# A change to a kernel

A Trainium2 kernel in Tile. Each change is traced through the code before it is run; then its result is given, and at the end why.

## The kernel

This version passes the check below. Parts that the changes do not touch are left out, as marked.

~~~python
from contextlib import ExitStack
from types import SimpleNamespace
import concourse.bass as bass
import concourse.tile as tile
from concourse import mybir
from concourse.masks import make_identity
from concourse._compat import with_exitstack
F32 = mybir.dt.float32
F16 = mybir.dt.float16
BF16 = mybir.dt.bfloat16
I32 = mybir.dt.int32
AF = mybir.ActivationFunctionType
ALU = mybir.AluOpType
AX = mybir.AxisListType
PSUM = bass.MemoryType.PSUM
DRAM = bass.MemoryType.DRAM
P = 128
# ... lines 18 to 22 left out
NP = 125
# ... lines 24 to 30 left out
TPG = 3
SLOT = 4
SW = 132
ROWW = SLOT * SW
SX = AD + 1
GSB = 12
RB = 6
RS = 4
def plan():
    global NBLK, TF, LEFT, NT, NG, R, REG, CAP, TOFF, MID, ROWS, ST
    NBLK = NN // NB
# ... lines 42 to 44 left out
    NG = -(-NT // TPG)
    R = (TPG * P + NBLK * (SLOT - 1)) // SLOT
    ROWS = NG * R
    assert ROWS < 65536
    row = lambda ng: ng * (TPG * P / NBLK + (SLOT - 1) / 2) / SLOT
    room = lambda ng: row(ng) + 3 * (ng * TPG * P / NBLK) ** 0.5 / SLOT
    g = max((i for i in range(1, NG) if room(i) <= 3 * P), default=1)
    REG = [(0, g), (g, NG)]
    CAP = [-(-int(room(g1 - g0)) // P) for g0, g1 in REG]
    TOFF = [0, CAP[0]]
    ST = sum(CAP)
    MID = [(g1 - g0) * R // 512 * 256 for g0, g1 in REG]
# ... lines 57 to 66 left out
):
    nc = tc.nc
    cp = ctx.enter_context(tc.tile_pool(name="cp", bufs=1))
    dram = ctx.enter_context(tc.tile_pool(name="dram", bufs=1, space=DRAM))
# ... lines 71 to 74 left out
    blk = dram.tile([ROWS + P * max(CAP), ROWW], F16, name="blk")
    starts = cp.tile([1, 2, NBLK], I32, name="starts")
    okr = cp.tile([P, NBLK, ST], F32, name="okr")
    ntots = cp.tile([P, 2, NBLK], F32, name="ntots")
    over = cp.tile([1, 1 + 2 * NBLK], I32, name="over")
    extra = dram.tile([NBLK, NP, NJ, SX], F32, name="extra")
    W = {}
    def weights(ps):
        return prepare(tc, cp, ident, ps, W, W_down, b_down, W_fusion, b_fusion, W_up, b_up,
                       sW1, sb1, sW2, sb2, sW3, sb3, eW1, eb1, eW2, eb2, eW3, eb3, gW, gb)
    edge_phase(tc, ident, ident16, blk, starts, okr, ntots, over, extra, src, edge, W_time, b_time, weights)
    overflow(tc, blk, starts, ntots, over, extra)
    node_phase(tc, ctx, cp, ident, ident16, blk, starts, okr, extra, x, W, out)
PE, VE, AC, GP, SY = "tensor", "vector", "scalar", "gpsimd", "sync"
SEEN = {PE: 200, VE: 140, AC: 170, GP: 140, SY: 0, None: 200}
LOG = None
ROOM = dict(ptrn=2, pmm=2, pnm=2, pd=1, oh2=28)
def schedule(streams, room, later):
    clock = dict.fromkeys((PE, VE, AC, GP, SY), 0)
    done = {}
    slots = {n: [0] * k for n, k in room.items()}
    turn = dict.fromkeys(room, 0)
    held = {}
    live = []
    def after(t, of, eng):
        return t + (0 if of == eng == PE else SEEN[of])
    def pull(s):
        while True:
            step = next(s.steps, None)
            if step is not None:
# ... lines 105 to 111 left out
    for make, blocks, price, lag, span in streams:
        s = SimpleNamespace(name=make.__name__, make=make, blocks=blocks, price=price, lag=lag, span=span,
                            at=-1, spent=0, steps=iter(()), ready=(0, None))
        live.append(s)
        pull(s)
    while live:
        can = []
        for s in live:
            eng, price, o = s.step
            at = clock[eng]
            if not o.get("free") and s.ready[1]:
                at = max(at, after(*s.ready, eng))
            needs = [done.get(k) for k in o.get("needs", ()) if k[1] >= 0]
            for k in o.get("takes", ()):
                needs.append((slots[k][turn[k]], None) if slots[k][turn[k]] is not None else None)
            if None not in needs:
                price = s.price[s.at] if isinstance(s.price, list) else s.price
                can.append((max([at] + [after(*d, eng) for d in needs]), s.lag + s.span * (s.at + s.spent / price), s))
        assert can, [(s.name, s.at, s.step) for s in live]
        first, _, s = min(can, key=lambda c: c[0])
        at, _, s = min((c for c in can if c[0] <= first + later and c[2].step[0] == s.step[0]), key=lambda c: c[1])
        eng, price, o = s.step
        end = at + price
        if LOG is not None:
# ... lines 136 to 144 stand in the diff
            held.setdefault((s.name, k), []).append(turn[k])
            slots[k][turn[k]] = None
            turn[k] = (turn[k] + 1) % room[k]
        for k in o.get("frees", ()):
            slots[k][held[o.get("of", s.name), k].pop(0)] = end
        pull(s)
def edge_phase(tc, ident, ident16, blk, starts, okr, ntots, over, extra, src, edge, W_time, b_time, weights):
    nc = tc.nc
    NBK = NBLK
    MT = GSB * TPG
    with ExitStack() as es:
        ec = es.enter_context(tc.tile_pool(name="ec", bufs=1))
        def iota(name, shape, pattern, base=0, cm=0, dt=F32):
            t = ec.tile(shape, dt, name=name)
# ... lines 159 to 161 left out
        nt3 = NG * TPG
        rp = es.enter_context(tc.tile_pool(name="rp", bufs=1))
        rps = es.enter_context(tc.tile_pool(name="rps", bufs=1, space=PSUM))
        ptr_ = es.enter_context(tc.tile_pool(name="e_tr", bufs=1, space=PSUM))
        ptp = es.enter_context(tc.tile_pool(name="e_t", bufs=2, space=PSUM))
        prt = es.enter_context(tc.tile_pool(name="e_rt", bufs=2, space=PSUM))
        ep = es.enter_context(tc.tile_pool(name="ep", bufs=2))
        eo = es.enter_context(tc.tile_pool(name="eo", bufs=6))
        room = dict(rps=1, tr=1, tp=2, rtp=2, oh=6, rt=3)
        batches = [(c, ga, min(GSB, g1 - ga), k) for c, (g0, g1) in enumerate(REG)
                   for k, ga in enumerate(range(g0, g1, GSB))]
        NBT = len(batches)
        tiles = []
        for c, ga, ng, k in batches:
            n = min((ga + ng) * TPG, NT) - ga * TPG
            tiles.append((ga * TPG, n, min(ga * TPG + n, TF) - ga * TPG))
        first1 = sum(1 for b in batches if b[0] == 0)
        lid16 = ec.tile([P, nt3], F16, name="lid16")
        nind = [ec.tile([P, sum(1 for b in batches if b[0] == c), NBK, MT], F16, name=f"nind{c}")
                for c in range(2)]
        bases, tots, BASE, XIs = [], [], [], []
        CH_B = 7
        idsq = {}
        def ids_load(c, u):
            mine = [i for i, b in enumerate(batches) if b[0] == c][u:u + CH_B]
            t0 = tiles[mine[0]][0]
            w = (batches[mine[-1]][1] + batches[mine[-1]][2]) * TPG - t0
            ids = rp.tile([P, CH_B * MT], I32, name="ids", bufs=2)
            z = min(w, TF - t0)
            if z < w:
                nc.gpsimd.memset(ids[:, z:w], NN)
                if LEFT:
                    nc.sync.dma_start(ids[:LEFT, z:z + 1], src[TF * P:].rearrange("(p o) -> p o", o=1))
            nc.sync.dma_start(ids[:, :z], src[:TF * P].rearrange("(p t) -> p t", t=TF)[:, t0:t0 + z])
            idsq[c, u] = ids, t0, w, mine
        ids_load(0, 0)
        aq = {}
        def fetch(b):
            t0, n, nf = tiles[b]
            yield SY, 3000, dict(needs=[("split", b - 2)], gives=("a", b), late=1500)
            a = ep.tile([P, MT, ED], F32, name="a")
            nc.sync.dma_start(a[:, :nf, :],
                              edge[:TF * P, :].rearrange("(p t) c -> p t c", t=TF)[:, t0:t0 + nf, :])
# ... lines 205 to 214 left out
        iotaM = iota("iotaM", [P, NBK, MT], [[1, NBK], [0, MT]], dt=F16)
# ... lines 216 to 219 left out
        ones16 = ec.tile([P, P], F16, name="ones16")
        nc.vector.memset(ones16, 1.0)
# ... lines 222 to 224 left out
        allb = ec.tile([P, 1], F32, name="allb")
        def early():
            nc.vector.tensor_scalar(UB32, q32f, pcol, None, op0=ALU.is_gt)
            nc.vector.tensor_scalar(allb, pcol, float(NBK), None, op0=ALU.is_lt)
            nc.vector.tensor_scalar(UB32, UB32, allb, None, op0=ALU.mult)
# ... lines 230 to 240 left out
        Z3 = ec.tile([P, NBK, TPG], BF16, name="Z3")
        Zf = ec.tile([P, NBK], F32, name="Zf")
        Zt = ec.tile([P, NBK], F32, name="Zt")
        def features_ready():
            yield VE, 100
            nc.vector.tensor_scalar_mul(btf, btf, SCT)
            yield VE, 135
            nc.vector.tensor_copy(bth, btf)
            yield VE, 100
            nc.vector.tensor_sub(bth[32:64], btf[32:64], bth[32:64])
            yield VE, 200
            nc.vector.tensor_copy(bt8, bth[:, None, :].to_broadcast([P, 8, AD]))
            yield PE, 400, dict(takes=["rps"])
            wps = rps.tile([P, 512], F32, name="rps")
            for q in range(4):
                nc.tensor.matmul(wps[32 * q:32 * q + 32, :AD], wt_nat, ident[:AD, :AD], start=True, stop=True,
                                 tile_position=(0, 32 * q))
            yield VE, 130, dict(frees=["rps"])
            nc.vector.tensor_scalar_mul(wtf, wps[:, :AD], SCT)
            yield VE, 100
            nc.vector.tensor_copy(wth, wtf)
            for q in range(4):
                r = slice(32 * q, 32 * q + 32)
                yield VE, 100
                nc.vector.tensor_copy(wb[r, 0, q // 2, :], wth[r, :])
                if q % 2 == 0:
                    yield VE, 100
                    nc.vector.tensor_sub(wb[r, 1, q // 2, :], wtf[r, :], wth[r, :])
            yield VE, 135, dict(gives=("weights", 0))
            nc.vector.tensor_scalar(nid16, ident, -1.0, None, op0=ALU.mult)
        def ranks_ready():
            yield VE, 200
            nc.vector.tensor_scalar(St, rowi, pcol, -1.0, op0=ALU.is_gt, op1=ALU.mult)
            yield VE, 200
            nc.vector.scalar_tensor_tensor(NU, ident, -float(1 << 26), St, op0=ALU.mult, op1=ALU.add)
            yield VE, 110
            nc.vector.tensor_scalar(Zf, rowi[:, :NBK], pcol, 131072.0, op0=ALU.is_equal, op1=ALU.mult)
            for q, w in ((1, 512.0), (2, 4.0)):
                yield VE, 140
                nc.vector.tensor_scalar(Zt, rowi[:, :NBK], float(32 * q), pcol, op0=ALU.add, op1=ALU.is_equal)
                yield VE, 140
                nc.vector.scalar_tensor_tensor(Zf, Zt, w, Zf, op0=ALU.mult, op1=ALU.add)
            yield VE, 150, dict(gives=("ranks", 0))
            nc.vector.tensor_copy(Z3, Zf[:, :, None].to_broadcast([P, NBK, TPG]))
        def count(c):
            g0, g1 = REG[c]
            ng = g1 - g0
            cnt = rp.tile([P, ng], F16, name="cnt")
            nc.gpsimd.memset(cnt, float(P * TPG))
            for u in range(0, nind[c].shape[1], CH_B):
                if (c, u) not in idsq:
                    yield SY, 500, dict(needs=[("found", c, u - 2 * CH_B)] if u >= 2 * CH_B else [], gives=("ids", c, u), late=2500)
                    ids_load(c, u)
                    yield VE, 180, dict(needs=[("ids", c, u)])
                else:
                    yield VE, 180
                ids, t0, w, mine = idsq.pop((c, u))
                bi = rp.tile([P, CH_B * MT], I32, name="bi")[:, :w]
                bf = rp.tile([P, CH_B * MT], F32, name="bf")[:, :w]
                lf = rp.tile([P, CH_B * MT], F32, name="lf")[:, :w]
                idf = rp.tile([P, CH_B * MT], F32, name="idf")[:, :w]
                b16 = rp.tile([P, CH_B * MT], F16, name="b16", bufs=2)
                nc.vector.tensor_copy(idf, ids[:, :w])
                yield VE, 180
                nc.vector.tensor_scalar(bi, idf, 1.0 / NB, -0.499, op0=ALU.mult, op1=ALU.add)
                yield VE, 180
                nc.vector.tensor_copy(bf, bi)
                yield VE, 300
                nc.vector.scalar_tensor_tensor(lf, bf, -float(NB), idf, op0=ALU.mult, op1=ALU.add)
                cr = idf
                yield VE, 180
# ... lines 312 to 345 stand in the diff
            yield VE, wide // 2 + 30
            nc.vector.tensor_copy(mf, mi)
            m16 = cnt
            yield VE, wide // 2 + 30
            nc.vector.tensor_copy(m16, mf)
            yield PE, ng // 2, dict(takes=["rps"])
            lps = rps.tile([P, 512], F32, name="rps")[:, :ng]
            nc.tensor.matmul(lps, UB16, m16, start=True, stop=True)
            yield AC, wide, dict(frees=["rps"])
            Lf = rp.tile([P, ng], F32, name="Lf")
            nc.scalar.copy(Lf, lps)
            sc = [rp.tile([P, ng], F32, name=f"sc{i}") for i in range(2)]
            cur, k, d = mf, 0, 1
            while d < ng:
                nxt = sc[k]
                yield VE, wide, dict(free=d == 1)
                nc.vector.tensor_add(nxt[:, d:], cur[:, d:], cur[:, :ng - d])
                yield VE, 70 + d // 2, dict(free=True)
# ... lines 364 to 366 left out
            tot = ec.tile([P, 1], F32, name=f"tot{c}")
            nc.vector.tensor_copy(tot, cur[:, ng - 1:ng])
            yield PE, 60, dict(takes=["rps"])
            bps = rps.tile([P, 512], F32, name="rps")[:, :1]
            nc.tensor.matmul(bps, UB32, tot, start=True, stop=True)
            pl = sc[k]
            yield VE, wide, dict(free=True)
            nc.vector.tensor_sub(pl, cur, mf)
            base = ec.tile([P, 1], F32, name=f"base{c}")
            yield VE, 70, dict(frees=["rps"])
            nc.vector.tensor_copy(base, bps)
            B16 = ec.tile([P, ng], F16, name=f"BASE{c}")
            nc.vector.memset(B16, 0.0)
            yield VE, 110
            nc.vector.tensor_copy(B16[64:96], Lf[64:96])
            Dt = Lf
            yield VE, wide
            nc.vector.scalar_tensor_tensor(Dt, pl, base, Lf, op0=ALU.add, op1=ALU.subtract)
            Di = mi
            yield VE, wide // 2 + 30
            nc.vector.tensor_copy(Di, Dt)
            Dq = mi
# ... lines 389 to 417 stand in the diff
            yield VE, wide // 2 + 30, dict(gives=("empties", c))
            nc.vector.tensor_scalar(XI, XI, tsb, None, op0=ALU.add)
            XIs.append(XI)
        def places():
            for c in range(2):
                g0 = REG[c][0]
                yield PE, 60, dict(takes=["rps"], needs=[("counted", 1)])
                ps = rps.tile([P, 512], F32, name="rps")
                nc.tensor.matmul(ps[:, :NBK], bases[c][:NBK, 0:1].to_broadcast([NBK, P]), ident[:NBK, :NBK],
                                 start=True, stop=True)
                yield VE, 100, dict(frees=["rps"])
                nc.vector.tensor_scalar_add(starts[:, c, :], ps[0:1, :NBK], float(g0 * R))
                yield PE, 60, dict(takes=["rps"])
                ps = rps.tile([P, 512], F32, name="rps")
                nc.tensor.matmul(ps[:, :NBK], tots[c][:NBK, 0:1].to_broadcast([NBK, P]), ident[:NBK, :NBK],
                                 start=True, stop=True)
                yield VE, 100, dict(frees=["rps"])
                nc.vector.tensor_copy(ntots[:, c, :], ps[:, :NBK])
                kf = rp.tile([P, NBK, CAP[c]], F32, name="sc0")
                nc.gpsimd.iota(kf, pattern=[[0, NBK], [1, CAP[c]]], base=0, channel_multiplier=CAP[c],
                               allow_small_or_imprecise_dtypes=True)
# ... lines 439 to 451 stand in the diff
            nc.vector.tensor_reduce(over[:, 0:1], over[:, 1:], axis=AX.X, op=ALU.max)
        def fills():
            zr = rp.tile([P, max(ROWW, 2 * NJ * SX)], F16, name="Lf")
            nc.gpsimd.memset(zr, 0.0)
            pad = max(CAP)
            yield SY, 500
            nc.sync.dma_start(blk[ROWS:, :].rearrange("(k p) w -> p k w", p=P),
                              zr[:, None, :ROWW].to_broadcast([P, pad, ROWW]))
            yield SY, 500
            zx = zr.bitcast(F32)[:NP, :NJ * SX]
            nc.sync.dma_start(extra.rearrange("b p j c -> p b (j c)"),
                              zx[:, None, :].to_broadcast([NP, NBK, NJ * SX]))
        pk = iota("pk", [P, GSB, TPG], [[0, GSB], [P, TPG]], cm=1)
        pkf = pk.rearrange("p g t -> p (g t)")
        iotaR = iota("iotaR", [P, SLOT, R], [[1, SLOT], [SLOT, R]], dt=F16)
        st = [{} for _ in batches]
        def begin(b):
            t0, n, _ = tiles[b]
            s = st[b]
            yield GP, 160, dict(needs=[("sorted", b - 2)])
            s["pay"] = ep.tile([P, MT, SW], F16, name="pay")
            nc.gpsimd.memset(s["pay"][:, :n, 128:129], 1.0)
            c, _, _, k = batches[b]
            yield GP, 240, dict(needs=[("lid", c, k // CH_B * CH_B)], gives=("pay", b))
            nc.gpsimd.tensor_copy(s["pay"][:, :n, 129:130], lid16[:, t0:t0 + n, None])
        def split(b):
# ... lines 478 to 487 stand in the diff
            t0, n, _ = tiles[b]
            ne = n + n % 2
            s = st[b]
            for q0 in range(0, ne, 16):
                k = min(16, ne - q0) // 2
                yield PE, 53 * k, dict(needs=[("split", b)], takes=["tr"], free=True)
                tr = ptr_.tile([P, 8, P], F16, name="tr")
                for q in range(k):
                    nc.tensor.transpose(tr[:, q, :], s["ah"][:, q0 + 2 * q:q0 + 2 * q + 2].rearrange("p a h c -> p (a h c)"),
                                        ident16)
                if q0 == 0:
                    s["aT"] = []
                yield AC, 50 + 107 * k, dict(needs=[("multiplied", b - 2)], frees=["tr"],
                                             gives=("turned", b) if q0 + 16 >= ne else ("turned", b, q0))
                if q0 == 0:
                    s["aT"] = ep.tile([P, MT // 2, P], F16, name="aT")
                nc.scalar.copy(s["aT"][:, q0 // 2:q0 // 2 + k, :], tr[:, :k, :])
        def features(b):
            t0, n, _ = tiles[b]
            ne = n + n % 2
            s = st[b]
            for q0 in range(0, ne, 8):
                w8 = min(8, ne - q0)
                wn = min(8, n - q0)
                q16 = q0 // 16 * 16
                yield PE, 80 * w8, dict(needs=[("turned", b) if q16 + 16 >= ne else ("turned", b, q16), ("weights", 0)],
                                        takes=["tp"], free=True, gives=("multiplied", b) if q0 + 8 >= ne else None)
                tp = ptp.tile([P, 8, AD], F32, name="tp")
                aT = s["aT"]
                nc.tensor.matmul(tp[:, :w8, :].rearrange("p a c -> p (a c)"), ones16,
# ... lines 518 to 523 left out
                yield AC, 50 + 54 * wn, dict(needs=[("pay", b)])
                pay = s["pay"]
                nc.scalar.activation(pay[:, q0:q0 + wn, 0:AD], tp[:, :wn], AF.Relu, scale=BELOW)
                yield PE, 27 * wn
                nc.tensor.matmul(tp[:, :wn, :], nid16, pay[:, q0:q0 + wn, 0:AD], start=False, stop=True,
                                 skip_group_check=True)
                yield AC, 50 + 54 * wn, dict(frees=["tp"], gives=("featured", b, q0 // 8))
                nc.scalar.activation(pay[:, q0:q0 + wn, AD:2 * AD], tp[:, :wn], AF.Relu)
        def where(b):
            c, ga, ngb, kb = batches[b]
            g0 = REG[c][0]
            t0, n, _ = tiles[b]
            st_ = st[b]
            V = ep.tile([P, MT], F32, name="V")
            for r0 in range(0, ngb, RB):
                rg = min(RB, ngb - r0)
                k = rg * TPG
                s = r0 * TPG
                yield PE, 190 * k // 18 * 2 + 31 * rg, dict(needs=[("counted", c), ("ranks", 0)], takes=["rps"], free=True)
                ind = nind[c][:, kb]
                ps = rps.tile([P, 512], F32, name="rps")[:, :NBK * RB * TPG].rearrange("p (b k) -> p b k", b=NBK)[:, :, :k]
                p4 = ps.rearrange("p b (g t) -> p b g t", t=TPG)
                i4 = ind[:, :, s:s + k].rearrange("p b (g t) -> p b g t", t=TPG)
                nc.tensor.matmul(ps, NU, ind[:, :, s:s + k], start=True, stop=False)
                for j in range(TPG - 1):
                    for jj in range(j + 1, TPG):
                        nc.tensor.matmul(p4[:, :, :, jj], neg16, i4[:, :, :, j], start=False, stop=False)
                for g in range(rg):
                    i = ga + r0 + g - g0
                    nc.tensor.matmul(p4[:, :, g, :], BASE[c][:, i:i + 1].to_broadcast([P, P]), Z3,
                                     start=False, stop=(g == rg - 1))
                nk = min(k, n - s)
                yield VE, 60 + 26 * nk, dict(frees=["rps"])
                nc.vector.tensor_reduce(V[:, s:s + nk], ps.rearrange("p b k -> p k b")[:, :nk, :], axis=AX.X, op=ALU.max)
            vi = ep.tile([P, MT], I32, name="vi")
            wi = ep.tile([P, MT], I32, name="wi")
            di = ep.tile([P, MT], I32, name="di")
            hi_ = ep.tile([P, MT], I32, name="hi_")
            lo_ = ep.tile([P, MT], I32, name="lo_")
# ... lines 563 to 567 left out
            yield VE, 88, dict(needs=[("spread", b - 2)], gives=("qf", b))
            qf = st_["qf"] = ep.tile([P, MT], F32, name="qf")
            nc.vector.tensor_copy(qf[:, s], wi[:, s])
            yield VE, 88, dict(free=True)
            nc.vector.tensor_scalar(wi[:, s], wi[:, s], 2, None, op0=ALU.logical_shift_right)
            yield VE, 88, dict(free=True)
            nc.vector.tensor_scalar(di[:, s], vi[:, s], 9, None, op0=ALU.arith_shift_right)
            yield VE, 106
            nc.vector.scalar_tensor_tensor(di[:, s], wi[:, s], float(g0 * R + MID[c]), di[:, s], op0=ALU.add, op1=ALU.add)
# ... lines 577 to 580 left out
            yield GP, 240, dict(needs=[("pay", b)])
            pay = st_["pay"]
            nc.gpsimd.tensor_copy(pay[:, s, 130], hi_[:, s])
            yield GP, 240, dict(gives=("placed", b), free=True)
            nc.gpsimd.tensor_copy(pay[:, s, 131], lo_[:, s])
        def groups(b):
            c, ga, ngb, _ = batches[b]
            for g in range(ga, ga + ngb):
                ts = [t for t in range(g * TPG, (g + 1) * TPG) if t < NT]
                yield g, ts, [P if t < TF else LEFT for t in ts]
        def spread(b):
            t0 = tiles[b][0]
            s = st[b]
            for g, ts, kp in groups(b):
                for i, t in enumerate(ts):
                    yield VE, 248, dict(needs=[("qf", b)], takes=["oh"], free=True,
                                        gives=("spread", b) if t == t0 + tiles[b][1] - 1 else ("oh", b, t))
                    if t == t0:
                        s["oh"] = {}
                    s["oh"][t] = oh = eo.tile([P, SLOT, R], F16, name="oh")
                    nc.vector.tensor_scalar(oh[:kp[i]], iotaR[:kp[i]], s["qf"][:kp[i], t - t0:t - t0 + 1], None,
                                            op0=ALU.is_equal)
        def sort(b):
            t0, n, _ = tiles[b]
            s = st[b]
            s["ps"] = {}
            for g, ts, kp in groups(b):
                last = g == batches[b][1] + batches[b][2] - 1
                for i, t in enumerate(ts):
                    yield PE, 55 * SLOT, dict(
                        needs=[("spread", b) if t == t0 + n - 1 else ("oh", b, t), ("featured", b, (t - t0) // 8), ("placed", b)],
                        takes=["rtp"] if i == 0 else [], frees=["oh"], of="spread",
                        gives=("sorted", b) if last and i == len(ts) - 1 else ("rows", b, g) if i == len(ts) - 1 else None)
                    if i == 0:
                        ps = s["ps"][g] = prt.tile([P, 2, 512], F32, name="rtp")
                    oh = s["oh"].pop(t)
                    for sl in range(SLOT):
                        nc.tensor.matmul(ps[:R, sl // 2, (sl % 2) * SW:(sl % 2 + 1) * SW],
                                         oh[:kp[i], sl, :], s["pay"][:kp[i], t - t0, :],
                                         start=(i == 0 and sl % 2 == 0),
                                         stop=(i == len(ts) - 1 and sl % 2 == 1), skip_group_check=True)
        def leave(b):
            c, ga, ngb, _ = batches[b]
            g0 = REG[c][0]
            s = st[b]
            for r0 in range(ga, ga + ngb, RS):
# ... lines 627 to 640 stand in the diff
                nc.vector.scalar_tensor_tensor(ox[:R, :w], rt[:R, :w, 128], 1.0, XIs[c][:R, r0 - g0:r0 + w - g0],
                                               op0=ALU.subtract, op1=ALU.mult)
# ... lines 643 to 670 stand in the diff
    def split(hi, lo, src, n):
        yield AC, 100 + int(0.83 * n)
        nc.scalar.activation(hi, src, AF.Copy, scale=SC)
        yield VE, 70 + int(1.05 * n)
        nc.vector.scalar_tensor_tensor(lo, src, SC, hi, op0=ALU.mult, op1=ALU.subtract)
    w1 = cp.tile([P, 2, 2, 768], F16, name="w1")
    w2 = cp.tile([P, 2, 2, P], F16, name="w2")
    ew2 = cp.tile([P, 2, 4, AD], F16, name="ew2")
    w3 = cp.tile([P, 2, 3, CH], F16, name="w3")
    wg = cp.tile([P, 2, 2, 4], F16, name="wg")
    wd = cp.tile([P, 2, 2, AD], F16, name="wd")
    wf = cp.tile([P, 2, 2 * AD], F16, name="wf")
    wu = cp.tile([P, 2, CH], F16, name="wu")
# ... lines 684 to 690 left out
    with tc.tile_pool(name="wp", bufs=1) as wp:
        def ld(*dmas):
            t = wp.tile([P, 512], F32, name="ld1", bufs=2)
# ... lines 694 to 698 left out
        def transposed(hi, lo, t, n, m):
            yield PE, 210, dict(takes=["rps"])
            ps = wps.tile([P, 512], F32, name="rps")[:, :P]
            nc.tensor.transpose(ps[:, :n], t, ident[:n, :n])
            w = wp.tile([P, P], F32, name="wtmp")
            yield VE, 200, dict(frees=["rps"])
            nc.vector.tensor_copy(w[:, :n], ps[:, :n])
            yield from split(hi, lo, w[:, :n], n)
        jobs = []
        for k in range(2):
            r = slice(k * P, (k + 1) * P)
            jobs.append((((lambda t: t[:, :256], sW1[r, :]),),
                         lambda t, k=k: split(w1[:, 0, k, :256], w1[:, 1, k, :256], t[:, :256], 256)))
            jobs.append((((parts(512, 4), eW1[:, r, :].rearrange("e p c -> p e c")),),
                         lambda t, k=k: split(w1[:, 0, k, 256:], w1[:, 1, k, 256:], t, 512)))
        jobs.append((((parts(2 * P, 2), sW2.rearrange("(k p) c -> p k c", p=P)),),
                     lambda t: split(w2[:, 0], w2[:, 1], parts(2 * P, 2)(t), 256)))
        jobs.append((((parts(4 * AD, 4), eW2.rearrange("e p c -> p e c")),),
                     lambda t: split(ew2[:, 0], ew2[:, 1], parts(4 * AD, 4)(t), 256)))
        jobs.append((((lambda t: t[:, :CH], sW3),), lambda t: split(w3[:, 0, 0, :], w3[:, 1, 0, :], t[:, :CH], 256)))
        jobs.append((((parts(512, 2), eW3.rearrange("(q e) p c -> (e p) q c", q=2)),),
                     lambda t: split(w3[:, 0, 1:, :], w3[:, 1, 1:, :], parts(512, 2)(t), 512)))
        jobs.append((((parts(8, 2), gW.rearrange("(k p) c -> p k c", p=P)),),
                     lambda t: split(wg[:, 0], wg[:, 1], parts(8, 2)(t), 8)))
        def down(t):
            for k in range(2):
                yield from transposed(wd[:, 0, k, :], wd[:, 1, k, :], t[:AD, k * P:(k + 1) * P], AD, P)
        def fusion(t):
            yield from transposed(wf[:, 0, :], wf[:, 1, :], t[:, :P], P, P)
        def up(t):
            for k in range(2):
                c = slice(k * P, (k + 1) * P)
                yield from transposed(wu[:, 0, c], wu[:, 1, c], parts(2 * P, 2)(t)[:, k, :], P, P)
# ... lines 732 to 737 left out
        row = lambda v: v.rearrange("(o c) -> o c", o=1)
        def bias_rows(dst, srcs, width, low):
            f = wp.tile([P, 512], F32, name="ld1", bufs=2)[:, :width]
            nc.gpsimd.memset(f, 0.0)
            for r, s in srcs:
                nc.sync.dma_start(f[r:r + s.shape[0], :], s)
            def rest(_):
                lo = wp.tile([P, CH], F16, name="blo")[:, :width]
                yield from split(dst, lo, f, width)
                yield VE, 100
                nc.vector.tensor_copy(dst[low, :], lo[low, :])
            return rest
        jobs.append((lambda: bias_rows(bd2, [(0, row(b_down)), (32, row(b_down))], AD, slice(32, 64)), None))
        jobs.append((lambda: bias_rows(bg2, [(0, row(gb)), (32, row(gb))], 4, slice(32, 64)), None))
        jobs.append((lambda: bias_rows(b14, [(0, eb3), (4, row(sb3)), (32, eb3), (64, eb3), (68, row(sb3))], CH,
                                       slice(64, 96)), None))
        ahead = []
        for i in range(len(jobs) + 1):
            if i < len(jobs):
                what, use = jobs[i]
                yield SY, 500, dict(free=i == 0, gives=("w", i), late=2500)
                if use is None:
                    use, t = what(), None
                else:
                    t = ld(*what)
                ahead.append((use, t))
            if i > 0:
                use, t = ahead.pop(0)
# ... lines 766 to 768 left out
                yield from g
# ... lines 770 to 784 left out
        for q in range(2):
            ci = wp.tile([P, 2, AD], F32, name="ci")
# ... lines 787 to 789 left out
            yield VE, 200, dict(free=True)
            nc.vector.tensor_scalar(s1, cf, pi, None, op0=ALU.is_equal)
            yield VE, 200, dict(free=True)
# ... lines 793 to 797 left out
def overflow(tc, blk, starts, ntots, over, extra):
    nc = tc.nc
    most = nc.values_load(over[0:1, 0:1], min_val=0, max_val=ROWS // P)
    with tc.If(most > 0):
        with tc.tile_pool(name="ov", bufs=1) as op, tc.tile_pool(name="ovp", bufs=1, space=PSUM) as opp:
# ... lines 803 to 806 left out
            for c in range(2):
                nc.gpsimd.iota(first[:, c:c + 1], pattern=[[0, 1]], base=P * CAP[c], channel_multiplier=1,
# ... lines 809 to 813 left out
            lid = op.tile([P, SLOT], F32, name="lid")
            e = op.tile([P, ROWW], F16, name="e")
            oh = op.tile([P, NJ, P], F16, name="oh")
            with tc.For_i(0, NBLK, 1) as b:
                nc.vector.memset(acc, 0.0)
                for c in range(2):
                    n = nc.values_load(over[0:1, bass.ds(b + (1 + c * NBLK), 1)], min_val=0, max_val=ROWS // P)
                    v = nc.values_load(starts[0:1, c, bass.ds(b, 1)], engines=[mybir.EngineType.SP],
                                       min_val=0, max_val=ROWS)
                    nc.vector.tensor_copy(own, ntots[:, c, bass.ds(b, 1)])
                    nc.vector.tensor_copy(pos, first[:, c:c + 1])
                    with tc.For_i(0, n, 1) as k:
                        at = nc.s_assert_within(v + (k * P + P * CAP[c]), 0, blk.shape[0] - P)
# ... lines 827 to 829 left out
                        nc.vector.tensor_scalar_add(pos, pos, float(P))
                        nc.vector.tensor_scalar(lid, e.rearrange("p (s c) -> p s c", s=SLOT)[:, :, 129], ok, None,
                                                op0=ALU.mult)
                        for sl in range(SLOT):
                            nc.vector.tensor_scalar(oh, col, lid[:, sl:sl + 1], None, op0=ALU.is_equal)
# ... lines 835 to 843 left out
def node_phase(tc, ctx, cp, ident, ident16, blk, starts, okr, extra, x, W, out):
    nc = tc.nc
    w1, w2, ew2, w3, wg, wd, wf, wu = (W[n] for n in "w1 w2 ew2 w3 wg wd wf wu".split())
    bd2, bg2, b14, bup, bcol, ones2, sel = (W[n] for n in "bd2 bg2 b14 bup bcol ones2 sel".split())
    np_ = ctx.enter_context(tc.tile_pool(name="np_", bufs=1))
# ... lines 849 to 871 left out
    io = ctx.enter_context(tc.tile_pool(name="io", bufs=2))
    sb = ctx.enter_context(tc.tile_pool(name="sb", bufs=2))
    sm = ctx.enter_context(tc.tile_pool(name="sm", bufs=2))
    ptr_ = ctx.enter_context(tc.tile_pool(name="ptr_", bufs=ROOM["ptrn"], space=PSUM))
    pmm = ctx.enter_context(tc.tile_pool(name="pmm", bufs=ROOM["pmm"], space=PSUM))
    pnm = ctx.enter_context(tc.tile_pool(name="pnm", bufs=ROOM["pnm"], space=PSUM))
    gp = ctx.enter_context(tc.tile_pool(name="gp", bufs=2))
    ohp = ctx.enter_context(tc.tile_pool(name="ohp", bufs=ROOM["oh2"]))
    pds = ctx.enter_context(tc.tile_pool(name="pds", bufs=ROOM["pd"], space=PSUM))
# ... lines 881 to 886 left out
        for _ in range(3):
# ... lines 888 to 893 left out
    def layernorm(src, xn, tag):
        st = sm.tile([NP, NJ, 1], F32, name=tag + "st")
# ... lines 896 to 915 left out
    def transposed(xn, pair, needs=()):
# ... lines 917 to 927 left out
    st = [{} for _ in range(NBLK)]
    def load(b):
        yield SY, 14000, dict(needs=[("aggregated", b - 2)], gives=("rows", b))
# ... lines 931 to 941 left out
        st[b].update(e=e, ex=ex)
        yield SY, 2000, dict(needs=[("pre", b - 2)], gives=("x", b))
# ... lines 944 to 946 left out
    def onehots(b):
        yield VE, 150, dict(needs=[("rows", b)])
        e = st[b]["e"]
        lid = sm.tile([P, ST, SLOT], F32, name="lid")
        nc.vector.tensor_mul(lid, e.rearrange("p t (s c) -> p t s c", s=SLOT)[:, :, :, 129],
                             okr[:, b, :, None].to_broadcast([P, ST, SLOT]))
        lid = lid.rearrange("p t s -> p (t s)")
# ... lines 954 to 971 left out
        yield AC, 270, dict(needs=[("mean", b - 2)], gives=("aggregated", b))
# ... lines 973 to 978 left out
        yield GP, 700, dict(gives=("sums", b))
        nc.gpsimd.tensor_add(sums[:, :, AD:129], sums[:, :, AD:129], st[b]["ex"])
    def pre(b):
        yield AC, 490, dict(needs=[("x", b)])
# ... lines 983 to 985 left out
        yield GP, 2300, dict(needs=[("x1", b - 2)])
# ... lines 987 to 989 left out
        yield GP, 2300, dict(gives=("xs", b))
# ... lines 991 to 1003 left out
        yield AC, 270, dict(needs=[("combined", b - 2)], frees=["pnm"], gives=("pre", b))
# ... lines 1005 to 1008 left out
        yield VE, 80, dict(needs=[("sums", b)])
# ... lines 1010 to 1013 left out
        yield VE, 80, dict(free=True)
        nc.vector.reciprocal(sums[:, :, 128:129], sums[:, :, 128:129])
        yield VE, 335, dict(needs=[("pre", b)], gives=("mean", b))
        comb, xs = st[b]["comb"], st[b]["xs"]
        nc.vector.tensor_mul(comb[:, :, AD:], sums[:, :, :AD], sums[:, :, 128:129].to_broadcast([NP, NJ, AD]))
        yield PE, 420, dict(takes=["ptrn"], gives=("combined", b))
# ... lines 1020 to 1026 left out
        yield VE, 590, dict(frees=["ptrn"])
        nc.vector.tensor_sub(clo, psc, chi)
        yield PE, 630, dict(takes=["pmm"])
# ... lines 1030 to 1033 left out
        yield AC, 560, dict(frees=["pmm"])
# ... lines 1035 to 1058 left out
        st[b].update(x1=x1, yh=yh, yl=yl)
# ... lines 1060 to 1071 left out
        yield VE, 80, dict(frees=["pnm"])
# ... lines 1073 to 1086 left out
        yield VE, 135, dict(free=True)
# ... lines 1088 to 1124 left out
        yield PE, 220, dict(takes=["ptrn"])
# ... lines 1126 to 1128 left out
        yield AC, 470, dict(needs=[("out", b - 2)], frees=["ptrn"], gives=("weighed", b))
# ... lines 1130 to 1148 left out
        yield PE, 1250, dict(needs=[("h", b, 0), ("h", b, 1)], takes=["pmm"], gives=("ps", b, 6))
# ... lines 1150 to 1211 left out
    B = range(NBLK)
# ... lines 1213 to 1239 left out
~~~

## The check

Each version is built for the chip and then run in the instruction-level simulator with its race detector on. The run must end, and the outputs must be finite and agree with the reference within bounds. A version can fail by a data race, a semaphore race, a deadlock, NaN or inf, wrong values, a read of memory that it has not written, or a refusal by the build. The simulator fills memory that was never written with NaN and refuses most reads of bytes that still belong to an earlier tile. Tile gives a tile its slot at its first write; tiles of one tag take their slots in the order in which the code first writes them, while other ready work may be reordered; a deadlock over slots is found when the kernel is built.

## Change 1, to the kernel above

~~~diff
--- before.py
+++ after.py
@@ -136,9 +136,9 @@
             LOG.append((at, price, eng, s.name, s.at, o))
         clock[eng] = end
         s.spent += price + SEEN[eng]
-        end += o.get("late", 0)
         if eng != SY:
             s.ready = max(s.ready, (end, eng), key=lambda r: r[0])
+        end += o.get("late", 0)
         if o.get("gives"):
             done[o["gives"]] = end, eng
         for k in o.get("takes", ()):
@@ -312,34 +312,37 @@
                 nc.vector.tensor_scalar(cr, lf, float(NB), None, op0=ALU.is_ge)
                 yield VE, 300, dict(gives=("found", c, u))
                 nc.vector.tensor_add(b16[:, :w], bf, cr)
-                for i in mine:
-                    k = batches[i][3]
-                    ngb = batches[i][2]
-                    v = batches[i][1] * TPG - t0
-                    piece = nind[c][:, k, :, :ngb * TPG]
-                    yield VE, 60 + 13 * ngb * TPG, dict(gives=("nind", c, k))
-                    nc.vector.tensor_tensor(piece, b16[:, None, v:v + ngb * TPG].to_broadcast([P, NBK, ngb * TPG]),
-                                            iotaM[:, :, :ngb * TPG], op=ALU.not_equal)
-                    yield PE, 32 * ngb, dict(takes=["rps"])
-                    cps = rps.tile([P, 512], F32, name="rps")[0:1, :NBK * ngb].rearrange("p (b g) -> p b g", b=NBK)
-                    p4 = piece.rearrange("p b (g t) -> p b g t", t=TPG)
-                    for t in range(TPG):
-                        nc.tensor.matmul(cps, ones16[:, 0:1], p4[:, :, :, t], start=(t == 0), stop=(t == TPG - 1))
-                    yield AC, 50 + 21 * ngb, dict(frees=["rps"])
-                    row = rp.tile([1, NBK, GSB], F16, name="row", bufs=2)
-                    nc.scalar.copy(row[:, :, :ngb], cps)
-                    yield SY, 300, dict(late=2300, gives=("cnt", c, k))
-                    ga = batches[i][1] - g0
-                    for q in range(3):
-                        nc.sync.dma_start(cnt[32 * q:32 * q + NBK, ga:ga + ngb], row[:, :, :ngb])
-                yield VE, 300
+                for i in [*mine, None]:
+                    if i is not None:
+                        c_, ga, ngb, k = batches[i]
+                        v = ga * TPG - t0
+                        piece = nind[c][:, k, :, :ngb * TPG]
+                        yield VE, 60 + 13 * ngb * TPG, dict(needs=[("found", c, u)], free=True, gives=("nind", c, k))
+                        nc.vector.tensor_tensor(piece, b16[:, None, v:v + ngb * TPG].to_broadcast([P, NBK, ngb * TPG]),
+                                                iotaM[:, :, :ngb * TPG], op=ALU.not_equal)
+                    if i != mine[0]:
+                        yield AC, 50 + 21 * was[2], dict(needs=[("summed", c, was[3])], frees=["rps"], free=True)
+                        row = rp.tile([1, NBK, GSB], F16, name="row", bufs=2)
+                        nc.scalar.copy(row[:, :, :was[2]], cps)
+                        yield SY, 300, dict(late=2300, gives=("cnt", c, was[3]))
+                        ga = was[1] - g0
+                        for q in range(3):
+                            nc.sync.dma_start(cnt[32 * q:32 * q + NBK, ga:ga + was[2]], row[:, :, :was[2]])
+                    if i is not None:
+                        was = batches[i]
+                        yield PE, 32 * was[2], dict(needs=[("nind", c, k)], takes=["rps"], free=True, gives=("summed", c, k))
+                        cps = rps.tile([P, 512], F32, name="rps")[0:1, :NBK * ngb].rearrange("p (b g) -> p b g", b=NBK)
+                        p4 = piece.rearrange("p b (g t) -> p b g t", t=TPG)
+                        for t in range(TPG):
+                            nc.tensor.matmul(cps, ones16[:, 0:1], p4[:, :, :, t], start=(t == 0), stop=(t == TPG - 1))
+                yield VE, 300, dict(needs=[("found", c, u)], free=True)
                 nc.vector.scalar_tensor_tensor(lf, cr, -float(NB), lf, op0=ALU.mult, op1=ALU.add)
                 yield VE, 180, dict(gives=("lid", c, u))
                 nc.vector.tensor_scalar_add(lid16[:, t0:t0 + w], lf, 1.0)
             wide = 60 + int(1.05 * ng)
             mi = rp.tile([P, ng], I32, name="mi")
             mf = rp.tile([P, ng], F32, name="mf")
-            yield VE, wide // 2 + 30, dict(needs=[("cnt", c, nind[c].shape[1] - 1)])
+            yield VE, wide // 2 + 30, dict(needs=[("cnt", c, nind[c].shape[1] - 1), ("empties", c - 1)])
             nc.vector.tensor_scalar(mi, cnt, -1.0, float(P * TPG + SLOT - 1), op0=ALU.mult, op1=ALU.add)
             yield VE, wide // 2 + 30
             nc.vector.tensor_scalar(mi, mi, 2, None, op0=ALU.logical_shift_right)
@@ -389,29 +392,35 @@
             Db = sc[1 - k]
             yield VE, wide // 2 + 30
             nc.vector.tensor_scalar(Dq[0:32], Di[0:32], 8, None, op0=ALU.logical_shift_right)
-            yield VE, wide // 2 + 30
+            yield VE, wide // 2 + 30, dict(free=True)
             nc.vector.tensor_scalar(Dq[32:64], Di[32:64], 255, None, op0=ALU.bitwise_and)
             yield VE, wide // 2 + 30
             nc.vector.tensor_copy(Db[0:64], Dq[0:64])
             yield VE, wide // 2 + 30
             nc.vector.tensor_copy(B16[32:64], Db[32:64])
-            yield VE, wide // 2 + 30, dict(gives=("counted", c))
+            yield VE, wide // 2 + 30, dict(gives=("counted", c), free=True)
             nc.vector.tensor_scalar_add(B16[0:32], Db[0:32], -float(MID[c] // 256))
             bases.append(base)
             tots.append(tot)
             BASE.append(B16)
+            more[c] = mf, pl, tot
+        more = {}
+        def empties(c):
+            g0, g1 = REG[c]
+            ng = g1 - g0
+            wide = 60 + int(1.05 * ng)
             XI = ec.tile([P, ng], F32, name=f"XI{c}")
             nc.gpsimd.iota(XI, pattern=[[R, ng]], base=g0 * R, channel_multiplier=1,
                            allow_small_or_imprecise_dtypes=True)
-            for what in (mf, pl):
-                yield PE, 4 * ng // 2, dict(takes=["rps"], free=True)
+            for i in range(2):
+                yield PE, 4 * ng // 2, dict(needs=[("counted", c)], takes=["rps"], free=True)
                 ups = rps.tile([P, 512], F32, name="rps")[:, :ng]
-                nc.tensor.matmul(ups, allb[:, 0:1].to_broadcast([P, P]), what, start=True, stop=True)
+                nc.tensor.matmul(ups, allb[:, 0:1].to_broadcast([P, P]), more[c][i], start=True, stop=True)
                 yield VE, wide + 60, dict(frees=["rps"])
                 nc.vector.tensor_sub(XI, XI, ups)
             yield PE, 60, dict(takes=["rps"], free=True)
             tps = rps.tile([P, 512], F32, name="rps")[:, :1]
-            nc.tensor.matmul(tps, allb[:, 0:1].to_broadcast([P, P]), tot, start=True, stop=True)
+            nc.tensor.matmul(tps, allb[:, 0:1].to_broadcast([P, P]), more[c][2], start=True, stop=True)
             tsb = rp.tile([P, 1], F32, name="tsb")
             yield VE, 70, dict(frees=["rps"])
             nc.vector.tensor_copy(tsb, tps)
@@ -439,13 +448,13 @@
                 yield VE, 60 + 26 * CAP[c]
                 nc.vector.tensor_tensor(okr[:, :, TOFF[c]:TOFF[c] + CAP[c]], kf,
                                         ntots[:, c, :, None].to_broadcast([P, NBK, CAP[c]]), op=ALU.is_lt)
-            more = rp.tile([1, 2, NBK], F32, name="more")
+            past = rp.tile([1, 2, NBK], F32, name="past")
             for c in range(2):
                 yield VE, 90
-                nc.vector.tensor_scalar(more[:, c, :], ntots[0:1, c, :], float(P * (1 - CAP[c]) - 1), 0.0,
+                nc.vector.tensor_scalar(past[:, c, :], ntots[0:1, c, :], float(P * (1 - CAP[c]) - 1), 0.0,
                                         op0=ALU.add, op1=ALU.max)
             yield VE, 110
-            nc.vector.tensor_copy(over[:, 1:], more.rearrange("p c b -> p (c b)"))
+            nc.vector.tensor_copy(over[:, 1:], past.rearrange("p c b -> p (c b)"))
             yield VE, 110
             nc.vector.tensor_scalar(over[:, 1:], over[:, 1:], 7, None, op0=ALU.logical_shift_right)
             yield VE, 110
@@ -478,10 +487,10 @@
             t0, n, _ = tiles[b]
             ne = n + n % 2
             s = st[b]
-            yield VE, 60 + 17 * n, dict(needs=[("a", b), ("turned", b - 2)])
+            yield AC, 100 + 27 * n, dict(needs=[("a", b), ("turned", b - 2)])
             a = aq.pop(b)
             s["ah"] = ah = ep.tile([P, MT, 2, ED], F16, name="ah")
-            nc.vector.tensor_copy(ah[:, :ne, 0, :], a[:, :ne, :])
+            nc.scalar.copy(ah[:, :ne, 0, :], a[:, :ne, :])
             yield VE, 60 + 34 * n, dict(gives=("split", b))
             nc.vector.tensor_sub(ah[:, :ne, 1, :], a[:, :ne, :], ah[:, :ne, 0, :])
         def turn(b):
@@ -627,14 +636,22 @@
                 w = min(RS, ga + ngb - r0)
                 for g in range(r0, r0 + w):
                     yield AC, 490, dict(needs=[("sorted", b) if g == ga + ngb - 1 else ("rows", b, g)], frees=["rtp"], of="sort",
-                                        free=True, takes=["rt"] if g == r0 else [])
+                                        free=True, takes=["rt"] if g == r0 else [],
+                                        gives=("left", b, r0) if g == r0 + w - 1 else None)
                     if g == r0:
-                        rt = ep.tile([P, RS, ROWW], F16, name="rt", bufs=room["rt"])
+                        rt = s["rt", r0] = ep.tile([P, RS, ROWW], F16, name="rt", bufs=room["rt"])
                     nc.scalar.copy(rt[:R, g - r0, :].rearrange("p (h c) -> p h c", h=2), s["ps"].pop(g)[:R, :, :2 * SW])
+        def send(b):
+            c, ga, ngb, _ = batches[b]
+            g0 = REG[c][0]
+            s = st[b]
+            for r0 in range(ga, ga + ngb, RS):
+                w = min(RS, ga + ngb - r0)
                 of = ep.tile([P, RS], F32, name="of")
                 ox = ep.tile([P, RS], F32, name="ox")
                 oi = ep.tile([P, RS], I32, name="oi")
-                yield VE, 75, dict(needs=[("empties", c)])
+                yield VE, 75, dict(needs=[("empties", c), ("left", b, r0)], free=True)
+                rt = s.pop(("rt", r0))
                 nc.vector.scalar_tensor_tensor(of[:R, :w], rt[:R, :w, 130], 256.0, rt[:R, :w, 131],
                                                op0=ALU.mult, op1=ALU.add)
                 yield VE, 75, dict(free=True)
@@ -643,28 +660,43 @@
                 yield VE, 75
                 nc.vector.tensor_sub(oi[:R, :w], of[:R, :w], ox[:R, :w])
                 for g in range(w):
-                    yield GP, 1033, dict(frees=["rt"] if g == w - 1 else [], late=2500 if g == w - 1 else 0)
+                    yield GP, 1033, dict(frees=["rt"] if g == w - 1 else [], of="leave", late=2500 if g == w - 1 else 0,
+                                         free=g > 0)
                     q = nc.gpsimd.indirect_dma_start(
                         out=blk[:, :], out_offset=bass.IndirectOffsetOnAxis(ap=oi[:R, g:g + 1], axis=0),
                         in_=rt[:R, g, :], in_offset=None)
                     tc.declare_no_dep(q.ins, group="rows", reason="each row has a place of its own")
                     tc.add_to_no_dep_group("rows", q.ins)
-        def side(k):
-            yield from (features_ready, ranks_ready, lambda: count(0), lambda: count(1), places, fills, lambda: weights(rps))[k]()
+        def count0(_):
+            yield from count(0)
+        def count1(_):
+            yield from count(1)
+        def ready(_):
+            yield from features_ready()
+            yield from ranks_ready()
+        def rest(_):
+            yield from places()
+            yield from fills()
+            yield from weights(rps)
         early()
         B = range(NBT)
         E = mybir.EngineType
         with tc.manual_schedule(engines={E.PE, E.DVE, E.Activation}):
-            schedule([(side, range(7), [3000, 2000, 20000, 100000, 3000, 1000, 20000], -3, 1),
+            schedule([(count0, [0], 27300, -4, 1),
+                      (empties, [0, 1], 2600, -1, 1),
+                      (ready, [0], 6300, -2, 1),
+                      (count1, [0], 121600, 0, 5),
+                      (rest, [0], 34400, 6, 8),
                       (fetch, B, 3000, 0, 1),
-                      (begin, B, 700, 0, 1),
-                      (split, B, 2220, 0, 1),
-                      (turn, B, 5000, 0, 1),
-                      (features, B, 14000, 0, 1),
-                      (where, B, 5000, 0, 1),
-                      (spread, B, 14000, 1, 1),
-                      (sort, B, 15000, 1, 1),
-                      (leave, B, 23000, 1, 1)], room, 100)
+                      (begin, B, 680, -0.5, 1),
+                      (split, B, 2500, -0.5, 1),
+                      (turn, B, 4140, -0.5, 1),
+                      (features, B, 11940, 0, 1),
+                      (where, B, 5490, 0, 1),
+                      (spread, B, 13970, 1, 1),
+                      (sort, B, 15120, 0.5, 1),
+                      (leave, B, 7920, 1, 1),
+                      (send, B, 16000, 1, 1)], room, 100)
 def prepare(tc, cp, ident, wps, W, W_down, b_down, W_fusion, b_fusion, W_up, b_up,
             sW1, sb1, sW2, sb2, sW3, sb3, eW1, eb1, eW2, eb2, eW3, eb3, gW, gb):
     nc = tc.nc
~~~

### Trace

1. Inventory in diff order.
 - Scheduler: `end += o.get("late", 0)` moves below the `s.ready` update; only the emission model's times change.
 - `count`, piece loop: touches `nind`, tag `rps` (1 slot), `row` (2), `cnt` (1). A `("found", c, u)` need is added, and the PSUM evacuation is delayed by one batch.
 - `count`, tail: `mi` now needs `("empties", c - 1)`; two steps become `free`.
 - `empties(c)` is a stream of its own, taking `mf, pl, tot` through the dict `more`.
 - `places`: tile `more` is renamed `past`.
 - `split`: the fp16 cast moves from DVE to `nc.scalar.copy`.
 - `leave` splits into `leave` and `send`; the `rt` tile passes through `s["rt", r0]`.
 - Streams: `side` is replaced by `count0`, `empties`, `ready`, `count1`, `rest`, all live at once, inside `manual_schedule` for PE, DVE and Activation.

2. The piece loop, one chunk, `mine` = i0..i6. Trip i0: piece 0 is written, the AC block is skipped (`i != mine[0]` is false), `was = batches[i0]`, and the matmul takes `rps`. Trip i1: piece 1, then the copy of batch 0's `cps` frees `rps`, then PE takes it again. Trip None: only the copy of batch 6. Is `cps` overwritten before its copy? No: the copy stands before the rebinding in the loop body. `was[2]` and `was[3]` are the old batch's ngb and k. This closes.

3. `split`: the ScalarE copy reads fp32 SBUF and writes fp16 SBUF. Tile orders the DVE subtract after it by the access to `ah`. The operands are legal for ScalarE.

4. `leave` and `send`: `s["rt", r0]` is set at the first trip of each r0. `send` pops it after needing `("left", b, r0)`, which the last copy of that r0 gives. `held` is keyed `("leave", "rt")`, and `of="leave"` matches. The name `more` in `count` resolves to the dict of `edge_phase`, assigned before any stream runs; with the rename to `past` there is no shadowing. Closed.

5. Which order held between `count(0)` and `count(1)`? The old `side` stream ran block 2 to its end before block 3. In the new list `count0` and `count1` are separate streams, and `pull(s)` runs each to its first yield at once. What holds `count1` back? Its first step is `yield SY, 500, dict(needs=[("found", c, u - 2 * CH_B)] if u >= 2 * CH_B else [] ...)`. For u = 0 the needs are empty. Then comes `yield VE, 180, dict(needs=[("ids", c, u)])`. The new `("empties", c - 1)` stands only before `mi`, after all chunks. So no need ties the chunk part of `count1` to `count0`.

6. Tags of that part: `bi`, `bf`, `lf`, `idf` all come from `rp` with `bufs=1`, and no name carries c. In `count0`, `idf` is written by `nc.vector.tensor_copy(idf, ids[:, :w])`, becomes `cr = idf`, and is last read by `scalar_tensor_tensor(lf, cr, ...)` after the whole piece loop. If the DVE copy into `count1`'s `idf` is emitted between these, it waits for a slot whose release depends on an instruction behind it on DVE.

7. Does `schedule` emit it there? Model times:
 - `count1`'s SY step can start at 0. Its priority is 0 and ties with `fetch` on SY, but `count1` stands earlier in the list, so it goes first. `done[("ids", 1, 0)]` = 500 + 2500 = 3000.
 - `count0` has six dependent VE steps of 180, 180, 180, 300, 180, 300. The five gaps between them add 140 each, so `found` comes near 2020, and the first piece waits another 140.
 - A full batch then costs DVE 60 + 13·36 = 528. The single `rps` slot costs PE 384 + 200 seen + AC 50 + 252 + 170 seen = 1056.
 So the DVE runs ahead and `count0`'s current step is often the AC copy, later than the DVE clock.

8. Does `count0`'s lag of -4 protect it? The choice is among steps with `c[0] <= first + later and c[2].step[0] == s.step[0]`, so a step on AC does not compete with one on VE. Once the clock passes 3000 and `count0` waits for `summed`, `count1`'s VE step is the early one on its engine. Other VE streams such as `ready` can delay it, but `ready` also has 140-unit gaps against `later` = 100. A count0 chunk of several batches stays open until well past 3000: seven batches would last to about 2160 + 7·1056 = 9500. The exact size of region 0 depends on NN and NB, which are left out; the price 27300 for `count0` fits about seven batches.

9. The machine's view: on DVE, `count1: tensor_copy(idf)` stands before `count0: scalar_tensor_tensor(lf, cr, ...)`. DVE order is fixed by `manual_schedule`, so the first cannot be passed over. It waits for `count0`'s `idf` slot, and the release needs the second. That is a cycle over slots.

10. Is there a second cycle of the same origin? `cnt` has one slot. `nc.gpsimd.memset(cnt, ...)` of `count1` is traced at the first `pull`, and GpSimd is not in the manual list, so it alone may be set aside. But `count1`'s DMAs from `row` into its `cnt` wait until `count0`'s `cnt` is released, which needs `m16 = cnt` to be read by the `UB16` matmul. With `row` at `bufs=2`, and the tag shared with `count0`, a third row copy of `count1` on Activation stalls that fixed queue. `count0`'s remaining row copies and `nc.scalar.copy(Lf, lps)` are behind it. This strengthens step 9.

11. Could `empties` or `rest` fail first? `empties(0)` reads `mf` and `pl` before `count1` may write its own `mf`, by the new need. `kf` in `places` reuses tag `sc0` after `("counted", 1)`, perhaps while `empties(1)` still reads `pl`; that depends on the parity of k and on lag -1 against 6. It is possible, but later than step 9.

12. Weighing: reads and writes stay ordered by Tile, so no race or wrong value is seen ahead of the cycle. The `idf` cycle follows from the missing need between the two count streams, the single slots, and the fixed DVE order; the `cnt`/`row` cycle backs it. The forecast is a slot deadlock that the build finds. The remaining doubt is the emission order, which rests on region sizes in left-out lines.

Verdict before the run: it deadlocks (chance of passing: 9 in 100).

### Result

The version deadlocked.

~~~text
DeadlockException: Deadlock detected!
Tile a_225 (needed by I-226, InstDMACopy from kernel.py::203) is waiting for a slot of tag 'a' (without tag= or offset=, a tile's tag is its name) of pool 'ep' (bufs=2); all of that tag's slots are held by a_168, a_189.
Tile ids_1115 (needed by I-1116, InstDMACopy from kernel.py::195) is waiting for a slot of tag 'ids' (without tag= or offset=, a tile's tag is its name) of pool 'rp' (bufs=2); all of that tag's slots are held by ids_161, ids_483.
Tile ld1_3888 (needed by I-3889, InstDMACopy from kernel.py::727) is waiting for a slot of tag 'ld1' (without tag= or offset=, a tile's tag is its name) of pool 'wp' (bufs=2); all of that tag's slots are held by ld1_3741, ld1_3763.
Tile cnt_149 (needed by I-150, InstMemset from kernel.py::289) is waiting for a slot of tag 'cnt' (without tag= or offset=, a tile's tag is its name) of pool 'rp' (bufs=1); all of that tag's slots are held by cnt_145.
Tile pay_1119 (needed by I-1120, InstMemset from kernel.py::482) is waiting for a slot of tag 'pay' (without tag= or offset=, a tile's tag is its name) of pool 'ep' (bufs=2); all of that tag's slots are held by pay_163, pay_413.
Tile ci_6624 (needed by I-6625, InstIota from kernel.py::819) is waiting for a slot of tag 'ci' (without tag= or offset=, a tile's tag is its name) of pool 'wp' (bufs=1); all of that tag's slots are held by ci_6537.
Tile idf_197 (needed by I-199, InstTensorCopy from kernel.py::303) is waiting for a slot of tag 'idf' (without tag= or offset=, a tile's tag is its name) of pool 'rp' (bufs=1); all of that tag's slots are held by idf_158.
If the tiles on a line above must be live at the same time, raise bufs= for their tag or give some of them another tag.
  line 1268, in kernel: with tile.TileContext(nc) as tc:
~~~

## Trying a fix

Step 9 found it: `idf_197` is `count1`'s, `idf_158` `count0`'s, one `idf` slot. The first `ids` load of `count1` must need `("counted", 0)`, covering every shared tag. `places` may have the same slip: `kf` reuses `sc0` without needing `("empties", 1)`.

~~~diff
--- before.py
+++ after.py
@@ -290,5 +290,5 @@
             for u in range(0, nind[c].shape[1], CH_B):
                 if (c, u) not in idsq:
-                    yield SY, 500, dict(needs=[("found", c, u - 2 * CH_B)] if u >= 2 * CH_B else [], gives=("ids", c, u), late=2500)
+                    yield SY, 500, dict(needs=[("found", c, u - 2 * CH_B)] if u >= 2 * CH_B else [("counted", c - 1)], gives=("ids", c, u), late=2500)
                     ids_load(c, u)
                     yield VE, 180, dict(needs=[("ids", c, u)])
@@ -431,5 +431,5 @@
             for c in range(2):
                 g0 = REG[c][0]
-                yield PE, 60, dict(takes=["rps"], needs=[("counted", 1)])
+                yield PE, 60, dict(takes=["rps"], needs=[("empties", 1)])
                 ps = rps.tile([P, 512], F32, name="rps")
                 nc.tensor.matmul(ps[:, :NBK], bases[c][:NBK, 0:1].to_broadcast([NBK, P]), ident[:NBK, :NBK],
~~~

All compute steps of `count1` now follow `("counted", 0)`, so each shared `rp` tile of `count0` has its last use emitted first, or is guarded by `("empties", 0)`. For c = 0 the key would hold -1 and be filtered out. The second need orders the reads of `pl` before `kf`, and `empties` does not depend on `rest`, so it adds no cycle. The risk is an unseen tag in left-out lines, or a second fault in the new stream order. Chance of passing: 85 in 100.

The patched version passed the check.

The run shows that the two needs together remove the deadlock; the patched version was not run on a chip. It cures the fault for the check with more order than needed: `count1`'s first `ids` load and all its chunk work are now emitted behind `("counted", 0)`, although `ids` has two slots. "covering every shared tag" is false: the `cnt` memset of `count1` is still traced at the first `pull`. Neither need was tested alone.

## Why change 1 failed

A first write to a tag whose slots are all held must be emitted behind the last use of the tile whose slot it takes, wherever a fixed engine order joins the two. Here `idf` has one slot, and `count1`'s copy into it stood on DVE ahead of `count0`'s last read of `cr`. The rule comes from the message and from the order that `manual_schedule` fixes. In the passing kernel `side(k)` was one stream, so `count(0)` was emitted to its end before `count(1)` began.

On a chip. The build stops while the instructions are being ordered, so no program exists and nothing reaches a chip.

The trace in hindsight. Steps 5, 6 and 9 decided it. One false number: step 7's "AC 50 + 252 + 170 seen = 1056". A freed slot is stored as `(slots[k][turn[k]], None)`, and `SEEN[None]` is 200, so the round is 384 + 200 + 302 + 200 = 1086. Step 8's "2160 + 7·1056 = 9500" then becomes 2160 + 7602 = 9762, which leaves its argument intact.

The seven batches rest on left-out region sizes and a price; the result settles that `count1`'s cast was emitted too early, not that count. Step 10's `cnt` conflict is in the message, but no `row` tile is listed, so its Activation stall is not shown. The patched version keeps the one `cnt` slot and passes, so that early memset can wait without a deadlock once the chunk work is ordered. Step 11's `sc0` doubt is closed there by a need.

To carry over. When one sequential emission stream is split into several, list each tag the parts share with its number of slots. Wherever a first write can find every slot held, find what keeps it behind the last use of the tile whose slot it takes in the fixed engine order.
